# A change to a kernel

A Trainium2 kernel in Tile for eight cores. Each change is traced through the code before it is run; then its result is given, and at the end why.

## The inputs

From the reference program:

~~~python
kernel_name = 'mk_flamingo_gated_d2_seqx_r8_3512eb'
~~~

The reference program's inputs, by name, type and shape, before any split over the cores:

~~~text
x: bfloat16 [16, 128, 128]
ctx_1024: bfloat16 [16, 128, 128]
g_xattn: bfloat16 [2]
g_ffn: bfloat16 [2]
L0_xattn_w_q: bfloat16 [128, 128]
L0_xattn_b_q: bfloat16 [128]
L0_xattn_w_k: bfloat16 [128, 128]
L0_xattn_b_k: bfloat16 [128]
L0_xattn_w_v: bfloat16 [128, 128]
L0_xattn_b_v: bfloat16 [128]
L0_xattn_w_o: bfloat16 [128, 128]
L0_xattn_b_o: bfloat16 [128]
L0_ffn_gate_w: bfloat16 [128, 64]
L0_ffn_shared_gate_w: bfloat16 [128, 1]
L0_ffn_shared_gate_up_w: bfloat16 [128, 512]
L0_ffn_shared_down_w: bfloat16 [256, 128]
L0_ffn_expert_gate_up_w: bfloat16 [64, 128, 128]
L0_ffn_expert_down_w: bfloat16 [64, 64, 128]
L1_xattn_Wq: bfloat16 [128, 128]
L1_xattn_bq: bfloat16 [128]
L1_xattn_Wk: bfloat16 [128, 128]
L1_xattn_bk: bfloat16 [128]
L1_xattn_Wv: bfloat16 [128, 128]
L1_xattn_bv: bfloat16 [128]
L1_xattn_Wo: bfloat16 [128, 128]
L1_xattn_bo: bfloat16 [128]
L1_ffn_W: bfloat16 [128, 128]
L1_ffn_b: bfloat16 [128]
L1_ffn_V_r: bfloat16 [128, 32]
L1_ffn_C: bfloat16 [128, 32]
~~~

## The kernel

This version passes the check below.

~~~python
import numpy as np
import ml_dtypes
import concourse.bass as bass
import concourse.tile as tile
from concourse import mybir
BF = mybir.dt.bfloat16
F32 = mybir.dt.float32
U32 = mybir.dt.uint32
AF = mybir.ActivationFunctionType
ALU = mybir.AluOpType
AX = mybir.AxisListType
EPS = 1e-5
CS = float(1.0 / np.sqrt(8.0))
B3 = ("core_a", "core_b", "hbm")
def input_shard_spec():
    return {"x": (B3, None, None), "ctx_1024": (B3, None, None)}
def _consts():
    ident = np.eye(128, dtype=np.float32)
    upper = np.triu(np.ones((128, 128), np.float32))
    ones = np.ones((128, 128), np.float32)
    head = (np.arange(128)[:, None] // 16 == np.arange(8)[None, :]).astype(np.float32)
    return np.concatenate([ident, upper, ones, head], axis=1)
def kernel(tc, ins, outs):
    nc = tc.nc
    out = outs[0]
    mm = nc.tensor.matmul
    pools = []
    def pool(cm):
        pools.append(cm)
        return cm.__enter__()
    const = pool(tc.sbuf_pool(name="const", bufs=1))
    work = pool(tc.sbuf_pool(name="work", bufs=2))
    psum = pool(tc.psum_pool(name="psum", bufs=2))
    def ps(shape, dt, tag, name):
        return psum.tile(shape, dt, tag=tag, bufs={"s": 2, "t": 2, "m": 4}[tag], name=name)
    cf = _consts()
    consts_d = nc.inline_tensor(cf.astype(ml_dtypes.bfloat16), name="k_consts")
    rank_np = -(np.arange(8)[None, :] < np.arange(8)[:, None]).astype(np.float32)
    rank_d = nc.inline_tensor(rank_np, name="k_rank")
    def load(eng, name, shape, src):
        t = const.tile(shape, BF, name=name)
        eng.dma_start(out=t[:], in_=src)
        return t
    x = load(nc.sync, "x", [128, 2, 128], ins["x"].rearrange("b s d -> s b d"))
    cst = load(nc.scalar, "cst", [128, cf.shape[1]], consts_d[:])
    ctxt = load(nc.sync, "ctxt", [128, 2, 128], ins["ctx_1024"].rearrange("b s d -> s b d"))
    ident = cst[:, 0:128]
    upper_ones = cst[:, 128:384]
    headm = cst[:, 384:392]
    names = [dict(zip("qkvo", ("w_q", "w_k", "w_v", "w_o"))), dict(zip("qkvo", ("Wq", "Wk", "Wv", "Wo")))]
    bnames = [dict(zip("qkvo", ("b_q", "b_k", "b_v", "b_o"))), dict(zip("qkvo", ("bq", "bk", "bv", "bo")))]
    W = {}
    rows = {}
    brow = const.tile([1, 4, 128], BF, name="brow")
    def loadw(eng, n, l):
        W[n, l] = load(eng, f"w{n}{l}", [128, 128], ins[f"L{l}_xattn_{names[l][n]}"][:, :])
    def loadb(eng, n, l):
        src = ins[f"L{l}_xattn_{bnames[l][n]}"][:]
        if n in "qk":
            k = "qk".index(n) + 2 * l
            eng.dma_start(out=brow[:, k, :], in_=src.unsqueeze(0))
            rows[n, l] = brow[:, k, :]
        else:
            rows[n, l] = load(eng, f"b{n}{l}", [128, 128], src.partition_broadcast(128))
    loadw(nc.gpsimd, "k", 0)
    loadb(nc.gpsimd, "k", 0)
    loadw(nc.gpsimd, "q", 0)
    loadb(nc.gpsimd, "q", 0)
    gt = const.tile([128, 4], BF, name="gt")
    nc.sync.dma_start(out=gt[:, 0:2], in_=ins["g_xattn"][:].partition_broadcast(128))
    loadw(nc.sync, "v", 0)
    loadb(nc.sync, "v", 0)
    nc.sync.dma_start(out=gt[:, 2:4], in_=ins["g_ffn"][:].partition_broadcast(128))
    loadw(nc.sync, "o", 0)
    loadb(nc.sync, "o", 0)
    wg = const.tile([128, 65], BF, name="wg")
    nc.sync.dma_start(out=wg[:, 0:64], in_=ins["L0_ffn_gate_w"][:, :])
    nc.sync.dma_start(out=wg[:, 64:65], in_=ins["L0_ffn_shared_gate_w"][:, :])
    wgu = const.tile([128, 2, 64, 64], BF, name="wgu")
    def load_gu(c):
        for k2 in range(2):
            nc.sync.dma_start(
                out=wgu[:, k2, 16 * c : 16 * c + 16, :],
                in_=ins["L0_ffn_expert_gate_up_w"][16 * c : 16 * c + 16, :, 64 * k2 : 64 * k2 + 64].rearrange(
                    "e h f -> h e f"
                ),
            )
    for n in "kq":
        loadw(nc.sync, n, 1)
        loadb(nc.sync, n, 1)
    wsgu = load(nc.sync, "wsgu", [128, 512], ins["L0_ffn_shared_gate_up_w"][:, :])
    load_gu(0)
    load_gu(1)
    wsd = load(nc.sync, "wsd", [128, 2, 128], ins["L0_ffn_shared_down_w"].rearrange("(c p) h -> p c h", p=128))
    pid = nc.sync.partition_id()
    rmask = const.tile([64, 8], F32, name="rmask")
    nc.sync.dma_start(out=rmask[:], in_=rank_d[bass.ds(pid, 1), :].flatten().partition_broadcast(64))
    load_gu(2)
    for n in "vo":
        loadw(nc.sync, n, 1)
        loadb(nc.sync, n, 1)
    load_gu(3)
    wd = const.tile([128, 16, 2, 128], BF, name="wd")
    wdv = ins["L0_ffn_expert_down_w"].rearrange("(q e) (i r) h -> (e i) q (r h)", e=4, r=2)
    for c in range(2):
        nc.sync.dma_start(
            out=wd[:, 8 * c : 8 * c + 8].rearrange("p q r h -> p q (r h)"), in_=wdv[:, 8 * c : 8 * c + 8, :]
        )
    wf = load(nc.sync, "wf", [128, 128], ins["L1_ffn_W"][:, :])
    vr = load(nc.sync, "vr", [128, 32], ins["L1_ffn_V_r"][:, :])
    cr = load(nc.sync, "cr", [128, 32], ins["L1_ffn_C"][:, :])
    bf = load(nc.sync, "bf", [128, 128], ins["L1_ffn_b"][:].partition_broadcast(128))
    def ct(shape, dt, name):
        return const.tile(shape, dt, name=name)
    mhalf = ct([128, 2], F32, "mhalf")
    wpad = [ct([128, 2, 2, 8, 16], BF, f"wpad{l}") for l in range(2)]
    bpad = [ct([128, 2, 2, 8, 16], BF, f"bpad{l}") for l in range(2)]
    mpad = ct([128, 2, 2, 8, 16], BF, "mpad")
    v1 = [ct([128, 2, 16, 9], BF, f"v1_{l}") for l in range(2)]
    onesb = ct([128, 256], BF, "onesb")
    headm32 = ct([128, 8], F32, "headm32")
    identf = ct([128, 128], F32, "identf")
    wgf = ct([128, 65], F32, "wgf")
    tg = ct([128, 4], F32, "tg")
    tgbo = [ct([128, 128], F32, f"tgbo{l}") for l in range(2)]
    tgbf = ct([128, 128], F32, "tgbf")
    xp = ct([128, 2, 128], F32, "xp")
    x1 = ct([128, 2, 128], F32, "x1")
    x2 = ct([128, 2, 128], F32, "x2")
    x2p = ct([128, 2, 128], F32, "x2p")
    x3 = ct([128, 2, 128], F32, "x3")
    ctxT = ct([128, 256], BF, "ctxT")
    qT = [ct([128, 2, 2, 128], BF, f"qT{l}") for l in range(2)]
    kTm = [ct([128, 8, 2, 256], BF, f"kTm{l}") for l in range(2)]
    kTp = [ct([128, 2, 256], BF, f"kTp{l}") for l in range(2)]
    vec, act, pl_ = nc.vector, nc.scalar, nc.gpsimd
    flat = mpad[:].rearrange("p b g i d -> p (b g i d)")
    def zero(t):
        vec.memset(t[:].rearrange("p b g i d -> p (b g i d)").bitcast(U32), 0)
    def warm(n):
        for _ in range(n):
            pd = ps([128, 512], F32, "t", "pd")
            mm(pd[:], flat[:, 0:128], flat, start=True, stop=True)
    def stats(xt, mv, ve, name):
        st = work.tile([128, 6], F32, tag="st", bufs=4, name=f"st_{name}")
        vec.bn_stats(st[:], xt)
        vec.bn_aggr(mv, st[:])
        if ve is not None:
            vec.tensor_scalar(ve, mv[:, 1:2], EPS, None, ALU.add)
    def stat_tiles(name):
        return ct([128, 2, 2], F32, f"mv_{name}"), ct([128, 2], F32, f"ve_{name}"), ct([128, 2], F32, f"rs_{name}")
    def power(rs, ve, n):
        pl_.tensor_tensor(rs, ve, mhalf[:, 0:n], ALU.pow)
    def normed(xt, mv, rs, dt, name):
        xn = work.tile([128, 128], dt, tag=f"xn{'b' if dt == BF else 'f'}", bufs=4, name=f"xn_{name}")
        vec.tensor_scalar(xn[:], xt, mv[:, 0:1], rs, ALU.subtract, ALU.mult)
        return xn
    def tr(dst, src, tag="m", eng=None):
        pt = ps([src.shape[-1], 128], BF, tag, "pt")
        nc.tensor.transpose(pt[:], src, ident)
        if eng is vec:
            vec.tensor_copy(dst, pt[:])
        else:
            act.copy(dst, pt[:])
    def pad_row(l, n, eng):
        f = eng.copy if eng is act else eng.tensor_copy
        a = "qk".index(n)
        f(bpad[l][0:1, a, :, :, 0:8], rows[n, l].rearrange("p (g i d) -> p g i d", g=2, i=8))
    def pad_w(n):
        vec.tensor_copy(
            wpad[0][:, "qk".index(n), :, :, 0:8], W[n, 0][:].rearrange("p (g i d) -> p g i d", g=2, i=8)
        )
    def k_proj(l, g):
        pk = ps([128, 256], F32, "m", "pk")
        mm(pk[:], wpad[l][:, 1, g].rearrange("p i d -> p (i d)"), ctxT[:], start=True, stop=False)
        mm(pk[:], bpad[l][:, 1, g].rearrange("p i d -> p (i d)"), onesb[:], start=False, stop=True)
        return pk
    def v_proj(l, b):
        pv = ps([128, 16, 8], F32, "m", "pv")
        mm(pv[:], ctxT[:, 128 * b : 128 * b + 128], W["v", l][:], start=True, stop=True)
        vec.tensor_tensor(
            v1[l][:, b, :, 0:8], pv[:], rows["v", l][:].rearrange("p (h d) -> p h d", d=8), ALU.add
        )
    def q_proj(l, b, xn):
        xnT = work.tile([128, 128], BF, tag="xnT", bufs=2, name="xnT")
        tr(xnT[:], xn[:])
        for g in range(2):
            pq = ps([128, 128], F32, "m", "pq")
            mm(pq[:], wpad[l][:, 0, g].rearrange("p i d -> p (i d)"), xnT[:], start=True, stop=False)
            mm(pq[:], bpad[l][:, 0, g].rearrange("p i d -> p (i d)"), onesb[:, 0:128], start=False, stop=True)
            act.mul(qT[l][:, b, g, :], pq[:], CS)
    units = [(0, 0), (0, 1), (1, 0), (1, 1)]
    class Attn:
        def __init__(self, l, xres, xo):
            self.l, self.xres, self.xo = l, xres, xo
            self.po, self.qm, self.pT, self.sm = {}, {}, {}, {}
        def S(self, k):
            b, g = units[k // 2]
            hh = k % 2
            sm = ps([128, 4, 128], F32, "s", "sm")
            mm(
                sm[:],
                qT[self.l][:, b, g, :],
                kTm[self.l][:, 4 * hh : 4 * hh + 4, g, 128 * b : 128 * b + 128],
                start=True,
                stop=True,
            )
            self.sm[k] = sm
        def X(self, k):
            b, g = units[k // 2]
            hh = k % 2
            vec.tensor_reduce(mpad[:, b, g, 4 * hh : 4 * hh + 4, 8:9], self.sm[k][:], AX.X, ALU.max, negate=True)
        def M(self, u):
            b, g = units[u]
            pq = ps([128, 128], F32, "m", "pqm")
            mm(pq[:], ident, qT[self.l][:, b, g, :], start=True, stop=False)
            mm(pq[:], mpad[:, b, g].rearrange("p i d -> p (i d)"), ident, start=False, stop=True)
            self.qm[u] = work.tile([128, 128], BF, tag="qm", bufs=3, name="qm")
            act.copy(self.qm[u][:], pq[:])
        def T(self, k):
            b, g = units[k // 2]
            st = ps([128, 4, 128], F32, "t", "st")
            for i in range(4):
                mm(
                    st[:, i, :],
                    kTm[self.l][:, 4 * (k % 2) + i, g, 128 * b : 128 * b + 128],
                    self.qm[k // 2][:],
                    start=True,
                    stop=True,
                )
            self.pT[k] = work.tile([128, 4, 128], BF, tag="pT", bufs=3, name="pT")
            act.activation(self.pT[k][:], st[:], AF.Exp)
        def A(self, k):
            b, g = units[k // 2]
            if b not in self.po:
                self.po[b] = ps([128, 16, 9], F32, "m", f"po{b}")
            for i in range(4):
                h = 8 * g + 4 * (k % 2) + i
                mm(self.po[b][:, h, :], self.pT[k][:, i, :], v1[self.l][:, b, h, :], start=True, stop=True)
        def F(self, b):
            po = self.po[b]
            rc = work.tile([128, 16, 1], F32, tag="rc", name="rc")
            vec.reciprocal(rc[:], po[:, :, 8:9])
            self.on = work.tile([128, 16, 8], BF, tag="on", name="on")
            vec.tensor_tensor(self.on[:], po[:, :, 0:8], rc[:].to_broadcast([128, 16, 8]), ALU.mult)
        def G(self, b):
            oT = work.tile([128, 128], BF, tag="oT", name="oT")
            tr(oT[:], self.on[:].rearrange("p h d -> p (h d)"))
            self.pw = ps([128, 128], F32, "m", "pw")
            mm(self.pw[:], oT[:], W["o", self.l][:], start=True, stop=True)
        def R(self, b):
            l = self.l
            vec.scalar_tensor_tensor(self.xo[b], self.pw[:], tg[:, l : l + 1], self.xres[b], ALU.mult, ALU.add)
        def run(self, steps, extra=None):
            for step in steps.split():
                if step[0].islower():
                    extra[step]()
                else:
                    getattr(self, step[0])(int(step[1]))
    PIPE = "S0 S1 X0 X1 S2 M0 X2 S3 X3 S4 T0 T1 X4 S5 M1 A0 X5 S6 T2 A1 X6 S7 T3 M2 X7 A2 T4 A3 F0 T5 M3 A4 T6 G0 A5 T7 R0"
    E = mybir.EngineType
    order = tc.manual_schedule(engines={E.PE, E.DVE, E.Activation})
    order.__enter__()
    pl_.memset(mhalf[:], -0.5)
    pl_.memset(onesb[:], 1.0)
    pl_.memset(v1[0][:], 1.0)
    zero(mpad)
    zero(wpad[0])
    zero(bpad[0])
    vec.memset(bpad[0][0:1, 1, :, :, 8:9], 1.0)
    vec.tensor_copy(headm32[:], headm)
    warm(6)
    for b in range(2):
        tr(ctxT[:, 128 * b : 128 * b + 128], ctxt[:, b, :])
    mva, vea, rsa = stat_tiles("a0")
    for b in range(2):
        stats(x[:, b, :], mva[:, b], None, f"a0{b}")
    vec.tensor_scalar(vea[:], mva[:, :, 1], EPS, None, ALU.add)
    power(rsa[:], vea[:], 2)
    pad_w("k")
    pad_row(0, "k", act)
    pad_row(0, "q", act)
    warm(1)
    pk = [k_proj(0, g) for g in range(2)]
    act.copy(kTp[0][:, 0, :], pk[0][:])
    xn = [normed(x[:, b, :], mva[:, b], rsa[:, b : b + 1], BF, f"a0{b}") for b in range(2)]
    pad_w("q")
    warm(2)
    def mask0(i):
        vec.tensor_scalar(kTm[0][:, i, 0, :], kTp[0][:, 0, :], headm32[:, i : i + 1], None, ALU.mult)
    def mask0a(i):
        act.mul(kTm[0][:, i, 1, :], pk[1][:], headm32[:, i : i + 1])
    for i in range(4):
        mask0(i)
    q_proj(0, 0, xn[0])
    at0 = Attn(0, [xp[:, b, :] for b in range(2)], [x1[:, b, :] for b in range(2)])
    at0.S(0)
    for i in range(4, 8):
        mask0(i)
    at0.S(1)
    for i in range(4):
        mask0a(i)
    at0.X(0)
    warm(1)
    q_proj(0, 1, xn[1])
    for i in range(4, 8):
        mask0a(i)
    act.activation(tg[:], gt[:], AF.Tanh)
    at0.X(1)
    at0.S(2)
    v_proj(0, 0)
    v_proj(0, 1)
    pl_.tensor_scalar(tgbo[0][:], rows["o", 0][:], tg[:, 0:1], None, ALU.mult)
    pl_.tensor_tensor(xp[:], x[:], tgbo[0][:].unsqueeze(1).to_broadcast([128, 2, 128]), ALU.add)
    pl_.tensor_copy(identf[:], ident)
    pl_.tensor_copy(wgf[:], wg[:])
    at0.run(PIPE.split("S2 ")[1])
    cnts = ct([64, 8, 1], F32, "cnts")
    of = ct([128, 2, 128], BF, "of")
    every = ct([128, 2, 8, 128], BF, "every")
    hiT = ct([128, 256], BF, "hiT")
    xfT = ct([128, 256], F32, "xfT")
    mask = ct([128, 2, 64], BF, "mask")
    WT = ct([64, 256], BF, "WT")
    t8 = ct([128, 2, 8], F32, "t8")
    nm = ct([128, 2], F32, "nm")
    ex = ct([128, 2, 64], F32, "ex")
    mvf, vef, rsf = stat_tiles("f")
    xf = {}
    pf = {}
    pl = ps([128, 2, 65], F32, "m", "pl")
    def r_stat(b):
        stats(x1[:, b, :], mvf[:, b], vef[:, b : b + 1], f"f{b}")
        power(rsf[:, b : b + 1], vef[:, b : b + 1], 1)
    def r_norm(b):
        xf[b] = normed(x1[:, b, :], mvf[:, b], rsf[:, b : b + 1], F32, f"f{b}")
        pf[b] = ps([128, 128], F32, "s", "pxf")
        nc.tensor.transpose(pf[b][:], xf[b][:], identf[:])
        act.copy(xfT[:, 128 * b : 128 * b + 128], pf[b][:])
    def r_logit(b):
        mm(pl[:, b, :], xfT[:, 128 * b : 128 * b + 128], wgf[:], start=True, stop=True)
    def r_hi(b):
        vec.tensor_copy(hiT[:, 128 * b : 128 * b + 128], xfT[:, 128 * b : 128 * b + 128])
    def r_top(b):
        vec.max(t8[:, b, :], pl[:, b, 0:64])
        rep = work.tile([128, 64], F32, tag="rep", name="rep")
        vec.match_replace(rep[:], t8[:, b, :], pl[:, b, 0:64], -3.0e38)
        vec.tensor_tensor(mask[:, b, :], rep[:], pl[:, b, 0:64], ALU.not_equal)
        vec.tensor_scalar(nm[:, b : b + 1], t8[:, b, 0:1], -1.0, None, ALU.mult)
        act.activation(ex[:, b, :], pl[:, b, 0:64], AF.Exp, bias=nm[:, b : b + 1])
    def w1T(n):
        pt = ps([128, 128], BF, "t", "ptw")
        nc.tensor.transpose(pt[:], W[n, 1][:], ident)
        if n in "kq":
            act.copy(wpad[1][:, "qk".index(n), :, :, 0:8], pt[:].rearrange("p (g i d) -> p g i d", g=2, i=8))
        else:
            t = ct([128, 128], BF, f"wT{n}")
            act.copy(t[:], pt[:])
            W[n, 1] = t
    def mask1(i, eng):
        if eng is act:
            act.mul(kTm[1][:, i], kTp[1][:], headm32[:, i : i + 1])
        else:
            vec.tensor_scalar(kTm[1][:, i], kTp[1][:], headm32[:, i : i + 1], None, ALU.mult)
    pl_.memset(wpad[1][:], 0.0)
    pl_.memset(bpad[1][:], 0.0)
    pl_.memset(bpad[1][0:1, 1, :, :, 8:9], 1.0)
    pl_.memset(v1[1][:], 1.0)
    pad_row(1, "k", pl_)
    pad_row(1, "q", pl_)
    pl_.tensor_scalar(tgbo[1][:], rows["o", 1][:], tg[:, 1:2], None, ALU.mult)
    w1T("k")
    w1T("q")
    r_stat(0)
    at0.run("A6 A7 F1")
    r_norm(0)
    at0.G(1)
    for g in range(2):
        pk = k_proj(1, g)
        act.copy(kTp[1][:, g, :], pk[:])
    r_logit(0)
    at0.R(1)
    r_stat(1)
    r_hi(0)
    r_top(0)
    mask1(0, vec)
    mask1(1, act)
    r_norm(1)
    mask1(2, vec)
    r_logit(1)
    mask1(3, act)
    r_hi(1)
    mask1(4, vec)
    r_top(1)
    thz = ct([128, 2, 1], F32, "thz")
    act.activation(thz[:], pl[:, :, 64:65], AF.Tanh, scale=0.5)
    dumm = ct([128, 2], F32, "dumm")
    act.activation(dumm[:, 0:1], thz[:, 0, :], AF.Silu)
    mask1(5, vec)
    pp = ps([64, 256], F32, "s", "pp")
    mm(pp[:], mask[:, 0, :], upper_ones, start=True, stop=False)
    mm(pp[:, 128:256], mask[:, 1, :], upper_ones[:, 0:128], start=False, stop=True)
    mycnt = ct([64, 1], F32, "mycnt")
    posT = ct([64, 256], F32, "posT")
    em = ct([128, 2, 64], F32, "em")
    sm8 = ct([128, 2], F32, "sm8")
    rc8 = ct([128, 2], F32, "rc8")
    sg0 = ct([128, 2], F32, "sg0")
    sg = ct([128, 2], F32, "sg")
    pre = ct([64, 8], F32, "pre")
    thr0 = ct([64, 1], F32, "thr0")
    thr = ct([64, 1], F32, "thr")
    WL = ct([64, 256], BF, "WL")
    wbc = ct([128, 16, 256], BF, "wbc")
    wl_d = nc.dram_tensor("wl_scratch", [64, 256], BF)
    vec.tensor_copy(mycnt[:], pp[:, 255:256])
    with tc.collective(replica_groups=[list(range(8))], shared_outs=[cnts[:]], sems=1) as cc:
        (recv,) = cc.sems
        n = cc.remote_dma_broadcast_einops(cnts[:], mycnt[:], remote_sem=recv, repeat="R p f -> S p R f")
        cc.wait_inc(recv, n, acquire=[cnts[:]])
    hb = ct([128, 16, 2, 256], BF, "hb")
    hw = ct([128, 16, 2, 256], BF, "hw")
    gv = wgu[:].rearrange("p a (q e) (f r) -> p a q r (e f)", e=4, r=2)
    py = [ps([128, 128], F32, "m", f"py{b}") for b in range(2)]
    ash = ct([128, 2, 256], BF, "ash")
    xsh = ct([128, 2, 128], F32, "xsh")
    gu = {}
    def mm_gate(q):
        pg = ps([128, 2, 256], F32, "s", "pg")
        pu = ps([128, 2, 256], F32, "t", "pu")
        for r in range(2):
            w = wsgu[:, 128 * r : 128 * r + 128] if q < 0 else gv[:, 0, q, r]
            mm(pg[:, r, :], w, hiT[:], start=True, stop=True)
        for r in range(2):
            w = wsgu[:, 256 + 128 * r : 384 + 128 * r] if q < 0 else gv[:, 1, q, r]
            mm(pu[:, r, :], w, hiT[:], start=True, stop=True)
        gu[q] = [pg, pu]
    def silu(q):
        sl_ = work.tile([128, 2, 256], BF, tag="sil", bufs=3, name="sil")
        act.activation(sl_[:], gu[q][0][:], AF.Silu)
        if q % 2 == 1 and 0 < q < 14:
            us = work.tile([128, 2, 256], BF, tag="us", bufs=3, name="us")
            act.copy(us[:], gu[q][1][:])
            gu[q][1] = us
        gu[q][0] = sl_
    def prod(q):
        vec.tensor_tensor(ash[:] if q < 0 else hb[:, q], gu[q][0][:], gu[q][1][:], ALU.mult)
    def scale(q):
        e = pl_ if q % 3 == 1 else vec
        e.tensor_tensor(hw[:, q], hb[:, q], wbc[:, q, :].unsqueeze(1).to_broadcast([128, 2, 256]), ALU.mult)
    def down(q):
        for r in range(2):
            for b in range(2):
                mm(
                    py[b][:],
                    hw[:, q, r, 128 * b : 128 * b + 128],
                    wd[:, q, r, :],
                    start=(q == 0 and r == 0),
                    stop=(q == 15 and r == 1),
                )
    mm_gate(-1)
    mm_gate(0)
    silu(-1)
    silu(0)
    for b in range(2):
        vec.scalar_tensor_tensor(
            em[:, b], ex[:, b], 1.0, mask[:, b, :], ALU.mult, ALU.mult, accum_out=sm8[:, b : b + 1]
        )
    vec.reciprocal(rc8[:], sm8[:])
    for b in range(2):
        wtok = work.tile([128, 64], BF, tag="wtok", name="wtok")
        vec.tensor_scalar(wtok[:], em[:, b], rc8[:, b : b + 1], None, ALU.mult)
        tr(WT[:, 128 * b : 128 * b + 128], wtok[:])
    vec.tensor_copy(posT[:], pp[:])
    vec.tensor_scalar(sg0[:], thz[:, :, 0], 0.5, 0.5, ALU.mult, ALU.add)
    vec.tensor_scalar(sg[:], sg0[:], tg[:, 2:3], None, ALU.mult)
    prod(-1)
    vec.scalar_tensor_tensor(
        pre[:], cnts[:].rearrange("p r f -> p (r f)"), 1.0, rmask[:], ALU.mult, ALU.mult, accum_out=thr0[:]
    )
    vec.tensor_scalar(thr[:], thr0[:], 64.0, None, ALU.add)
    vec.scalar_tensor_tensor(WL[:], posT[:], thr[:, 0:1], WT[:], ALU.is_le, ALU.mult)
    nc.sync.dma_start(out=wl_d[:, :], in_=WL[:])
    for c in range(2):
        for e4 in range(4):
            src = wl_d[:, :].rearrange("(q e) t -> e q t", e=4)[e4][8 * c : 8 * c + 8]
            nc.sync.dma_start(
                out=wbc[32 * e4 : 32 * e4 + 32, 8 * c : 8 * c + 8, :], in_=src.partition_broadcast(32)
            )
    prod(0)
    psh = []
    def shared_down(b):
        psh.append(ps([128, 128], F32, "m", "psh"))
        for c in range(2):
            mm(psh[b][:], ash[:, c, 128 * b : 128 * b + 128], wsd[:, c, :], start=(c == 0), stop=(c == 1))
        vec.scalar_tensor_tensor(xsh[:, b, :], psh[b][:], sg[:, b : b + 1], x1[:, b, :], ALU.mult, ALU.add)
    vrT = ct([32, 128], BF, "vrT")
    crT = ct([32, 128], BF, "crT")
    weff = ct([128, 128], BF, "weff")
    def ffn_w():
        tr(vrT[:], vr[:])
        tr(crT[:], cr[:])
        pwf = ps([128, 128], F32, "m", "pwf")
        mm(pwf[:], wf[:], ident, start=True, stop=False)
        mm(pwf[:], vrT[:], crT[:], start=False, stop=True)
        act.copy(weff[:], pwf[:])
        pl_.tensor_scalar(tgbf[:], bf[:], tg[:, 3:4], None, ALU.mult)
    LAG = 10
    for q in range(1, 16):
        mm_gate(q)
        silu(q)
        prod(q)
        if q == 1:
            shared_down(0)
            shared_down(1)
        if q in (2, 3):
            mask1(4 + q, vec)
        if q == 4:
            w1T("v")
            w1T("o")
        if q in (5, 6):
            v_proj(1, q - 5)
        if q >= LAG:
            scale(q - LAG)
            down(q - LAG)
    act.activation(dumm[:, 1:2], gu[15][0][:, 0, 0:1], AF.Exp)
    ffn_w()
    for q in range(16 - LAG, 16):
        scale(q)
        down(q)
    for b in range(2):
        vec.scalar_tensor_tensor(x2[:, b, :], py[b][:], tg[:, 2:3], xsh[:, b, :], ALU.mult, ALU.add)
    mvb, veb, rsb = stat_tiles("a1")
    for b in range(2):
        stats(x2[:, b, :], mvb[:, b], None, f"a1{b}")
    vec.tensor_scalar(veb[:], mvb[:, :, 1], EPS, None, ALU.add)
    power(rsb[:], veb[:], 2)
    pl_.tensor_tensor(x2p[:], x2[:], tgbo[1][:].unsqueeze(1).to_broadcast([128, 2, 128]), ALU.add)
    xn = [normed(x2[:, b, :], mvb[:, b], rsb[:, b : b + 1], BF, f"a1{b}") for b in range(2)]
    q_proj(1, 0, xn[0])
    at1 = Attn(1, [x2p[:, b, :] for b in range(2)], [x3[:, b, :] for b in range(2)])
    at1.run("S0 S1")
    q_proj(1, 1, xn[1])
    at1.run(PIPE.split("S1 ")[1])
    mvg, veg, rsg = stat_tiles("g")
    x3p = {}
    with tc.collective(replica_groups=[list(range(8))], shared_outs=[every[:]], sems=2) as cc:
        def f_stat(b):
            stats(x3[:, b, :], mvg[:, b], veg[:, b : b + 1], f"g{b}")
            power(rsg[:, b : b + 1], veg[:, b : b + 1], 1)
            x3p[b] = work.tile([128, 128], F32, tag="x3p", name="x3p")
            pl_.tensor_tensor(x3p[b][:], x3[:, b, :], tgbf[:], ALU.add)
        def f_out(b):
            xn = normed(x3[:, b, :], mvg[:, b], rsg[:, b : b + 1], BF, f"g{b}")
            xnT = work.tile([128, 128], BF, tag="xnT", bufs=2, name="xnT")
            tr(xnT[:], xn[:])
            pf_ = ps([128, 128], F32, "m", "pf")
            mm(pf_[:], xnT[:], weff[:], start=True, stop=True)
            return pf_
        def f_send(b, pf_):
            vec.scalar_tensor_tensor(of[:, b, :], pf_[:], tg[:, 3:4], x3p[b][:], ALU.mult, ALU.add)
            n = cc.remote_dma_broadcast_einops(
                every[:, b], of[:, b, :], remote_sem=cc.sems[b], repeat="R p f -> S p R f"
            )
            cc.wait_inc(cc.sems[b], n, acquire=[every[:, b]])
            nc.sync.dma_start(out=out.rearrange("(r b) s d -> b s r d", r=8)[b], in_=every[:, b])
        f_stat(0)
        at1.run("A6 A7 F1")
        p0 = f_out(0)
        at1.run("G1")
        f_send(0, p0)
        at1.run("R1")
        f_stat(1)
        p1 = f_out(1)
        f_send(1, p1)
    order.__exit__(None, None, None)
    for cm in reversed(pools):
        cm.__exit__(None, None, None)
~~~

## The check

Each version is built for the chip and then run in the instruction-level simulator with its race detector on. The run must end, and the outputs must be finite and agree with the reference within bounds. A version can fail by a data race, a semaphore race, a deadlock, NaN or inf, wrong values, a read of memory that it has not written, or a refusal by the build. The simulator fills memory that was never written with NaN and refuses most reads of bytes that still belong to an earlier tile. Tile gives a tile its slot at its first write; tiles of one tag take their slots in the order in which the code first writes them, while other ready work may be reordered; a deadlock over slots is found when the kernel is built.

## Change 1, to the kernel above

~~~diff
--- before.py
+++ after.py
@@ -62,10 +62,10 @@
             rows[n, l] = brow[:, k, :]
         else:
             rows[n, l] = load(eng, f"b{n}{l}", [128, 128], src.partition_broadcast(128))
-    loadw(nc.gpsimd, "k", 0)
-    loadb(nc.gpsimd, "k", 0)
-    loadw(nc.gpsimd, "q", 0)
-    loadb(nc.gpsimd, "q", 0)
+    loadw(nc.scalar, "k", 0)
+    loadb(nc.sync, "k", 0)
+    loadw(nc.sync, "q", 0)
+    loadb(nc.sync, "q", 0)
     gt = const.tile([128, 4], BF, name="gt")
     nc.sync.dma_start(out=gt[:, 0:2], in_=ins["g_xattn"][:].partition_broadcast(128))
     loadw(nc.sync, "v", 0)
@@ -134,13 +134,13 @@
     kTm = [ct([128, 8, 2, 256], BF, f"kTm{l}") for l in range(2)]
     kTp = [ct([128, 2, 256], BF, f"kTp{l}") for l in range(2)]
     vec, act, pl_ = nc.vector, nc.scalar, nc.gpsimd
-    flat = mpad[:].rearrange("p b g i d -> p (b g i d)")
+    wz = ct([128, 512], BF, "wz")
     def zero(t):
         vec.memset(t[:].rearrange("p b g i d -> p (b g i d)").bitcast(U32), 0)
     def warm(n):
         for _ in range(n):
             pd = ps([128, 512], F32, "t", "pd")
-            mm(pd[:], flat[:, 0:128], flat, start=True, stop=True)
+            mm(pd[:], wz[:, 0:128], wz[:], start=True, stop=True)
     def stats(xt, mv, ve, name):
         st = work.tile([128, 6], F32, tag="st", bufs=4, name=f"st_{name}")
         vec.bn_stats(st[:], xt)
@@ -193,7 +193,7 @@
     class Attn:
         def __init__(self, l, xres, xo):
             self.l, self.xres, self.xo = l, xres, xo
-            self.po, self.qm, self.pT, self.sm = {}, {}, {}, {}
+            self.po, self.qm, self.pT, self.sm, self.st = {}, {}, {}, {}, {}
         def S(self, k):
             b, g = units[k // 2]
             hh = k % 2
@@ -215,8 +215,10 @@
             pq = ps([128, 128], F32, "m", "pqm")
             mm(pq[:], ident, qT[self.l][:, b, g, :], start=True, stop=False)
             mm(pq[:], mpad[:, b, g].rearrange("p i d -> p (i d)"), ident, start=False, stop=True)
+            self.pq = pq
+        def Q(self, u):
             self.qm[u] = work.tile([128, 128], BF, tag="qm", bufs=3, name="qm")
-            act.copy(self.qm[u][:], pq[:])
+            act.copy(self.qm[u][:], self.pq[:])
         def T(self, k):
             b, g = units[k // 2]
             st = ps([128, 4, 128], F32, "t", "st")
@@ -228,8 +230,10 @@
                     start=True,
                     stop=True,
                 )
+            self.st[k] = st
+        def E(self, k):
             self.pT[k] = work.tile([128, 4, 128], BF, tag="pT", bufs=3, name="pT")
-            act.activation(self.pT[k][:], st[:], AF.Exp)
+            act.activation(self.pT[k][:], self.st[k][:], AF.Exp)
         def A(self, k):
             b, g = units[k // 2]
             if b not in self.po:
@@ -257,64 +261,78 @@
                     extra[step]()
                 else:
                     getattr(self, step[0])(int(step[1]))
-    PIPE = "S0 S1 X0 X1 S2 M0 X2 S3 X3 S4 T0 T1 X4 S5 M1 A0 X5 S6 T2 A1 X6 S7 T3 M2 X7 A2 T4 A3 F0 T5 M3 A4 T6 G0 A5 T7 R0"
+    PIPE = (
+        "S2 X2 M0 Q0 S3 X3 S4 X4 T0 E0 T1 M1 Q1 E1 S5 X5 S6 X6 A0 T2 E2 M2 Q2 S7 X7 A1 T3 E3 A2 T4 E4 M3 Q3 A3 F0 "
+        "T5 E5 A4 T6 E6 G0 A5 T7 R0 E7"
+    )
     E = mybir.EngineType
-    order = tc.manual_schedule(engines={E.PE, E.DVE, E.Activation})
+    order = tc.manual_schedule(engines={E.PE, E.DVE, E.Activation, E.Pool})
     order.__enter__()
     pl_.memset(mhalf[:], -0.5)
     pl_.memset(onesb[:], 1.0)
     pl_.memset(v1[0][:], 1.0)
-    zero(mpad)
+    vec.memset(wz[:].bitcast(U32), 0)
     zero(wpad[0])
     zero(bpad[0])
     vec.memset(bpad[0][0:1, 1, :, :, 8:9], 1.0)
+    zero(mpad)
     vec.tensor_copy(headm32[:], headm)
     warm(6)
     for b in range(2):
         tr(ctxT[:, 128 * b : 128 * b + 128], ctxt[:, b, :])
     mva, vea, rsa = stat_tiles("a0")
-    for b in range(2):
-        stats(x[:, b, :], mva[:, b], None, f"a0{b}")
+    stats(x[:, 0, :], mva[:, 0], None, "a00")
+    stats(x[:, 1, :], mva[:, 1], None, "a01")
     vec.tensor_scalar(vea[:], mva[:, :, 1], EPS, None, ALU.add)
     power(rsa[:], vea[:], 2)
     pad_w("k")
     pad_row(0, "k", act)
-    pad_row(0, "q", act)
     warm(1)
     pk = [k_proj(0, g) for g in range(2)]
-    act.copy(kTp[0][:, 0, :], pk[0][:])
-    xn = [normed(x[:, b, :], mva[:, b], rsa[:, b : b + 1], BF, f"a0{b}") for b in range(2)]
+    pad_row(0, "q", act)
+    for g in range(2):
+        act.copy(kTp[0][:, g, :], pk[g][:])
     pad_w("q")
+    xn = {0: normed(x[:, 0, :], mva[:, 0], rsa[:, 0:1], BF, "a00")}
     warm(2)
-    def mask0(i):
-        vec.tensor_scalar(kTm[0][:, i, 0, :], kTp[0][:, 0, :], headm32[:, i : i + 1], None, ALU.mult)
-    def mask0a(i):
-        act.mul(kTm[0][:, i, 1, :], pk[1][:], headm32[:, i : i + 1])
+    def mask0(i, g, eng=None):
+        if eng is act:
+            act.mul(kTm[0][:, i, g, :], kTp[0][:, g, :], headm32[:, i : i + 1])
+        else:
+            vec.tensor_scalar(kTm[0][:, i, g, :], kTp[0][:, g, :], headm32[:, i : i + 1], None, ALU.mult)
     for i in range(4):
-        mask0(i)
+        mask0(i, 0)
     q_proj(0, 0, xn[0])
     at0 = Attn(0, [xp[:, b, :] for b in range(2)], [x1[:, b, :] for b in range(2)])
-    at0.S(0)
+    at0.run("S0")
     for i in range(4, 8):
-        mask0(i)
-    at0.S(1)
+        mask0(i, 0)
+    at0.run("S1 X0")
+    xn[1] = normed(x[:, 1, :], mva[:, 1], rsa[:, 1:2], BF, "a01")
     for i in range(4):
-        mask0a(i)
-    at0.X(0)
+        mask0(i, 1, act)
+    at0.run("X1")
     warm(1)
+    for i in range(4, 8):
+        mask0(i, 1)
+    at0.run(PIPE.split(" S4")[0])
     q_proj(0, 1, xn[1])
-    for i in range(4, 8):
-        mask0a(i)
     act.activation(tg[:], gt[:], AF.Tanh)
-    at0.X(1)
-    at0.S(2)
-    v_proj(0, 0)
-    v_proj(0, 1)
+    for b in range(2):
+        v_proj(0, b)
     pl_.tensor_scalar(tgbo[0][:], rows["o", 0][:], tg[:, 0:1], None, ALU.mult)
     pl_.tensor_tensor(xp[:], x[:], tgbo[0][:].unsqueeze(1).to_broadcast([128, 2, 128]), ALU.add)
     pl_.tensor_copy(identf[:], ident)
     pl_.tensor_copy(wgf[:], wg[:])
-    at0.run(PIPE.split("S2 ")[1])
+    pl_.memset(wpad[1][:], 0.0)
+    pl_.memset(bpad[1][:], 0.0)
+    pl_.memset(bpad[1][0:1, 1, :, :, 8:9], 1.0)
+    pl_.memset(v1[1][:], 1.0)
+    pl_.memset(kTm[1][:, 0:4], 0.0)
+    pl_.memset(kTm[1][:, 4:8], 0.0)
+    pad_row(1, "k", pl_)
+    pad_row(1, "q", pl_)
+    at0.run("S4" + PIPE.split(" S4")[1])
     cnts = ct([64, 8, 1], F32, "cnts")
     of = ct([128, 2, 128], BF, "of")
     every = ct([128, 2, 8, 128], BF, "every")
@@ -357,47 +375,35 @@
             t = ct([128, 128], BF, f"wT{n}")
             act.copy(t[:], pt[:])
             W[n, 1] = t
-    def mask1(i, eng):
-        if eng is act:
-            act.mul(kTm[1][:, i], kTp[1][:], headm32[:, i : i + 1])
-        else:
-            vec.tensor_scalar(kTm[1][:, i], kTp[1][:], headm32[:, i : i + 1], None, ALU.mult)
-    pl_.memset(wpad[1][:], 0.0)
-    pl_.memset(bpad[1][:], 0.0)
-    pl_.memset(bpad[1][0:1, 1, :, :, 8:9], 1.0)
-    pl_.memset(v1[1][:], 1.0)
-    pad_row(1, "k", pl_)
-    pad_row(1, "q", pl_)
-    pl_.tensor_scalar(tgbo[1][:], rows["o", 1][:], tg[:, 1:2], None, ALU.mult)
+    def mask1(i):
+        nc.sync.dma_start(out=kTm[1][16 * i : 16 * i + 16, i], in_=kTp[1][16 * i : 16 * i + 16])
     w1T("k")
     w1T("q")
     r_stat(0)
     at0.run("A6 A7 F1")
     r_norm(0)
     at0.G(1)
+    r_logit(0)
+    at0.R(1)
+    r_stat(1)
     for g in range(2):
         pk = k_proj(1, g)
         act.copy(kTp[1][:, g, :], pk[:])
-    r_logit(0)
-    at0.R(1)
-    r_stat(1)
+    for i in range(8):
+        mask1(i)
     r_hi(0)
     r_top(0)
-    mask1(0, vec)
-    mask1(1, act)
+    warm(3)
     r_norm(1)
-    mask1(2, vec)
     r_logit(1)
-    mask1(3, act)
     r_hi(1)
-    mask1(4, vec)
     r_top(1)
     thz = ct([128, 2, 1], F32, "thz")
     act.activation(thz[:], pl[:, :, 64:65], AF.Tanh, scale=0.5)
     dumm = ct([128, 2], F32, "dumm")
     act.activation(dumm[:, 0:1], thz[:, 0, :], AF.Silu)
-    mask1(5, vec)
-    pp = ps([64, 256], F32, "s", "pp")
+    pl_.tensor_scalar(tgbo[1][:], rows["o", 1][:], tg[:, 1:2], None, ALU.mult)
+    pp = ps([64, 256], F32, "m", "pp")
     mm(pp[:], mask[:, 0, :], upper_ones, start=True, stop=False)
     mm(pp[:, 128:256], mask[:, 1, :], upper_ones[:, 0:128], start=False, stop=True)
     mycnt = ct([64, 1], F32, "mycnt")
@@ -456,12 +462,8 @@
                     hw[:, q, r, 128 * b : 128 * b + 128],
                     wd[:, q, r, :],
                     start=(q == 0 and r == 0),
-                    stop=(q == 15 and r == 1),
+                    stop=(q == 10 and r == 1),
                 )
-    mm_gate(-1)
-    mm_gate(0)
-    silu(-1)
-    silu(0)
     for b in range(2):
         vec.scalar_tensor_tensor(
             em[:, b], ex[:, b], 1.0, mask[:, b, :], ALU.mult, ALU.mult, accum_out=sm8[:, b : b + 1]
@@ -470,7 +472,12 @@
     for b in range(2):
         wtok = work.tile([128, 64], BF, tag="wtok", name="wtok")
         vec.tensor_scalar(wtok[:], em[:, b], rc8[:, b : b + 1], None, ALU.mult)
-        tr(WT[:, 128 * b : 128 * b + 128], wtok[:])
+        tr(WT[:, 128 * b : 128 * b + 128], wtok[:], "m", vec)
+    mm_gate(-1)
+    mm_gate(0)
+    silu(-1)
+    silu(0)
+    mm_gate(1)
     vec.tensor_copy(posT[:], pp[:])
     vec.tensor_scalar(sg0[:], thz[:, :, 0], 0.5, 0.5, ALU.mult, ALU.add)
     vec.tensor_scalar(sg[:], sg0[:], tg[:, 2:3], None, ALU.mult)
@@ -484,7 +491,7 @@
     for c in range(2):
         for e4 in range(4):
             src = wl_d[:, :].rearrange("(q e) t -> e q t", e=4)[e4][8 * c : 8 * c + 8]
-            nc.sync.dma_start(
+            (nc.sync if e4 % 2 == 0 else nc.gpsimd).dma_start(
                 out=wbc[32 * e4 : 32 * e4 + 32, 8 * c : 8 * c + 8, :], in_=src.partition_broadcast(32)
             )
     prod(0)
@@ -505,29 +512,39 @@
         mm(pwf[:], vrT[:], crT[:], start=False, stop=True)
         act.copy(weff[:], pwf[:])
         pl_.tensor_scalar(tgbf[:], bf[:], tg[:, 3:4], None, ALU.mult)
-    LAG = 10
+    late = {10: [0], 11: [2, 1], 12: [3], 13: [4, 5], 14: [6], 15: [7, 8]}
     for q in range(1, 16):
-        mm_gate(q)
         silu(q)
+        if q < 15:
+            mm_gate(q + 1)
         prod(q)
         if q == 1:
             shared_down(0)
             shared_down(1)
-        if q in (2, 3):
-            mask1(4 + q, vec)
         if q == 4:
             w1T("v")
             w1T("o")
         if q in (5, 6):
             v_proj(1, q - 5)
-        if q >= LAG:
-            scale(q - LAG)
-            down(q - LAG)
+        if q == 12:
+            ffn_w()
+        if q in late:
+            for d in late[q]:
+                scale(d)
+            for d in late[q]:
+                if d % 3 != 1:
+                    down(d)
+            if q in (12, 14):
+                down({12: 1, 14: 4}[q])
     act.activation(dumm[:, 1:2], gu[15][0][:, 0, 0:1], AF.Exp)
-    ffn_w()
-    for q in range(16 - LAG, 16):
+    for q in (13, 9, 11, 12, 14, 15, 10):
         scale(q)
-        down(q)
+        if q % 3 != 1:
+            down(q)
+        if q == 11:
+            down(7)
+    down(13)
+    down(10)
     for b in range(2):
         vec.scalar_tensor_tensor(x2[:, b, :], py[b][:], tg[:, 2:3], xsh[:, b, :], ALU.mult, ALU.add)
     mvb, veb, rsb = stat_tiles("a1")
@@ -539,9 +556,10 @@
     xn = [normed(x2[:, b, :], mvb[:, b], rsb[:, b : b + 1], BF, f"a1{b}") for b in range(2)]
     q_proj(1, 0, xn[0])
     at1 = Attn(1, [x2p[:, b, :] for b in range(2)], [x3[:, b, :] for b in range(2)])
-    at1.run("S0 S1")
+    at1.run("S0 S1 X0 X1")
+    at1.run(PIPE.split(" M0")[0])
     q_proj(1, 1, xn[1])
-    at1.run(PIPE.split("S1 ")[1])
+    at1.run("M0" + PIPE.split(" M0")[1])
     mvg, veg, rsg = stat_tiles("g")
     x3p = {}
     with tc.collective(replica_groups=[list(range(8))], shared_outs=[every[:]], sems=2) as cc:
~~~

### Trace

1. Hunks in order, no judgement yet.
 - Loads: `w_k` moves to the scalar queue; `b_k`, `w_q`, `b_q` move to sync.
 - New `wz` [128,512] BF replaces `flat` in `warm` (tag "t").
 - `Attn`: `M` splits into `M`/`Q`, `T` into `T`/`E`; new `self.st`, `self.pq`.
 - New `PIPE`; Pool joins `manual_schedule`.
 - Prologue: `zero(mpad)` later; both `kTp[0]` halves are filled; the masks read SBUF; `xn` becomes a dict.
 - Pool memsets for layer 1 come earlier, plus zeros for `kTm[1]`; `mask1` becomes eight sync DMAs.
 - `k_proj(1)` moves; `warm(3)` is added; `tgbo[1]` moves; `pp` goes from "s" to "m".
 - `WT` copies move to DVE, ahead of the gates; `mm_gate(1)` is hoisted; half of the `wbc` loads go on gpsimd.
 - Expert loop: gates run one ahead; new `late` table, new tail, stop at q=10; `ffn_w` at q=12.
 - Layer 1 attention is split at `M0`.

2. Loads and `wz`. Each moved load keeps its destination and source, with BF on both sides, so no cast. `vec.memset(wz[:].bitcast(U32), 0)` covers 512 BF as 256 words and precedes `warm(6)`. `mpad` is still zeroed before the first `X0`, so `M`, which reads all 16 columns of each head, finds no unwritten bytes. The `pd` tiles have no reader and are free after their own matmul. `wz` adds 1 KiB per partition, a small growth.

3. Layer 0 operands. `S0`/`S1` need `qT` for b=0 and `kTm[0]` g=0, i 0-3 and 4-7 in turn; each one's mask loop precedes it. `S2` needs g=1, i 0-3, written by `mask0(i, 1, act)`; `S3` needs i 4-7, written by the DVE loop before the `S2 X2 M0 Q0 S3 X3` prefix. `kTp[0][:, 1]` is now written by `act.copy(kTp[0][:, g, :], pk[g][:])`. `S4` needs b=1, and `q_proj(0, 1, xn[1])` sits between prefix and remainder. `xn[1]` is defined after `X0`. `PIPE` holds " S4" once, so nothing is lost in the split.

4. PIPE data order. `M0` needs X0, X1; `M1` needs X2, X3; `M2` needs X4, X5; `M3` needs X6, X7: all earlier. `Q0` precedes T0, T1; `Q1` precedes T2, T3; `Q2` precedes T4, T5; `Q3` precedes T6, T7. `self.pq` is read by the `Q` directly after its `M`, so no other unit replaces it. Each `A` follows its `E`; `F0` follows A3; E7 precedes the later `A7`. The `G0` read of `self.on` comes before `F1` rebinds it.

5. Can the attention slots lock up? "s" has two: S2 waits X0, S3 X1, S4 X2, up to S7 on X5, each earlier on DVE. "t" has two: T2 waits E0, T3 waits E1, T7 waits E5, each earlier on Activation. `pT` has three: E3 waits A0, E4 A1, E6 A3, E7 A5, each earlier on PE. `qm` has three: Q3 waits T0 and T1. In "m", `po0` is held to F0 and `po1` to F1, with `pqm`, `pt` and `pw` short-lived. Every awaited release is earlier in the order; no cycle.

6. Pool in program order. Its stream is memsets, `power`, `tgbo[0]` (waits on `tg`, whose Tanh is already issued by Activation), `xp`, casts, layer 1 memsets, `pad_row`, then the `rsf` powers. None waits on an engine instruction that itself needs a later Pool instruction. `pad_row(1, ..., pl_)` touches SBUF only. The later `scale` on Pool reads `hb` and `wbc`, both SBUF. In the last collective, `f_send(0)` precedes the Pool power of `f_stat(1)`; every core sends part 0 before that point, so a wait placed on Pool would still be met. The engine that carries `wait_inc` is not printed.

7. `mask1` as DMA. `headm` is one exactly where p//16 == i, so the product is nonzero only on rows 16i to 16i+15. The DMA copies `kTp[1][16i:16i+16]`, shape [16,2,256], into `kTm[1][16i:16i+16, i]`, same shape: i=0 rows 0-15, i=3 rows 48-63, i=7 rows 112-127. Remaining rows come from the two Pool memsets, which cover i 0-3 and 4-7. Tile tracks memset against DMA and DMA against matmul. The leading dim alone steps partitions, as the Trainium skill's page "DMA: Bandwidth & Descriptors" demands. The values equal the masked product.

8. Router "m" slots with `pp`. After F1: `pt` and `pw` of G1, then `pl`, then `pk`, `pk`. `pw` is released by R1, which comes before the `pk` pair in DVE order, and `pt` by its copy. At `pp`, `pl` has finished or finishes at `thz`; `pp` then stays until `posT` while two `WT` transposes use other slots. The `WT` copy is [64,128] BF from PSUM to SBUF on VectorE, a legal read. At most one tensor operand of any added DVE instruction is in PSUM.

9. Hoisted `mm_gate(1)`. `pg(1)` needs `silu(-1)`, issued already. `pu(1)` needs `prod(-1)`, which comes later in the text. What stands before it on DVE: `posT`, `sg0`, `sg`; these need `pp`, `thz` and `tg`, none produced by `mm_gate(1)`. So PE waits and DVE proceeds. At q=1 `mm_gate(2)` needs `silu(0)` and, for `pu(2)`, either `prod(0)` or the copy in `silu(1)`; `prod(0)` stands behind the count exchange, which needs nothing from gate 2. At q=8, `pu(9)` waits for the copy in `silu(7)`. At q=14, `pu(15)` waits for the copy in `silu(13)`.

10. The tight place: `w1T` at q=4, with two "t" tiles already out. Live are `pu(4)` and `pu(5)`, because `mm_gate(5)` is now issued first. `ptw` for v takes the slot freed by `prod(4)`. Does `ptw` for o then need `pu(5)`, whose release is the `us` copy in `silu(5)`, behind o's own copy on Activation? With strict slot rotation that would be a cycle. Tile takes slots from a free pool: v's `ptw` is freed by its `act.copy`, which stands before o's, so o takes that slot. A strict rotation would also have locked the base, where `py0`, `py1` are live through `ffn_w` with three further "m" tiles. The suspicion closes on the free pool.

11. Expert tail by count. Downs in order: 0, 2, 3, 1, 5, 6, 4, 8, 9, 11, 7, 12, 14, 15, 13, 10: sixteen, each once. Scales: 0, 2, 1, 3, 4, 5, 6, 7, 8, 13, 9, 11, 12, 14, 15, 10: sixteen, each before its down. Start falls on q=0, r=0, the first write to each `py`; stop on q=10, the last. The two `py` tiles have separate banks, so one start does not clear the other's bits. `ffn_w` at q=12 holds two `py` slots and cycles three short tiles through the other two. `psh` and `pv` have drained by DVE.

12. `wbc` on two queues. `wl_d` is written on sync and read on sync and gpsimd. The Trainium skill's DMA page says that even one queue does not order two DMAs, so the same-queue reads already required a completion wait. Tile records the dependence and emits the wait; moving the reader to Pool changes the waiting sequencer. The eight destinations are disjoint quadrants and halves. The tracking of a raw `dram_tensor` is not shown in the code, which leaves some risk.

13. Layer 1. "S0 S1 X0 X1", then "S2 X2", then `q_proj(1, 1)`, then "M0 Q0 S3 ...": S4 still follows b=1's projection. `mpad` reuse waits on layer 0's `M` reads through tracking. Tail steps A6, A7, F1 follow E7.

14. Weighing. No cycle, unwritten read or wrong index was found. The riskiest new accesses are the o transpose in "t" at q=4, closed by the earlier `act.copy(t[:], pt[:])` of v, and the cross-queue read of `wl_d`, closed by dependence tracking. The forecast is a pass.

Verdict before the run: it passes the check (chance of passing: 79 in 100).

### Result

The version passed the check.

## Why change 1 passed

A near version read memory that it had not written, or went out of bounds:

~~~text
concourse.bass_interp.WorkerFailure: Worker process crashed during simulation: 1 (exit code 1), 2 (exit code 1), 3 (exit code 1), 4 (exit code 1), 5 (exit code 1), 6 (exit code 1), 7 (exit code 1), 8 (exit code 1)
Worker 1 raised RuntimeError: Attempt to read data for sbuf tensor hw_585 (id: 123) accessed memory that's uninitialized
(The other workers' errors are in this exception's `raised`, and on stderr.)
~~~

From that version to this one:

~~~diff
--- before.py
+++ after.py
@@ -535,6 +535,6 @@
                 if d % 3 != 1:
                     down(d)
-            if q > 11:
-                down(3 * (q - 12) + 1)
+            if q in (12, 14):
+                down({12: 1, 14: 4}[q])
     act.activation(dumm[:, 1:2], gu[15][0][:, 0, 0:1], AF.Exp)
     for q in (13, 9, 11, 12, 14, 15, 10):
@@ -542,4 +542,6 @@
         if q % 3 != 1:
             down(q)
+        if q == 11:
+            down(7)
     down(13)
     down(10)
~~~

The easiest place to break is the pairing of `scale` and `down`. `scale(d)` is the only writer of `hw[:, d]`, `down(d)` reads it on PE, and `manual_schedule` keeps PE, DVE and Pool in the order written. A `down` written ahead of its `scale` therefore has no earlier write to wait for. This rule comes from the code.

In the near version `if q > 11: down(3 * (q - 12) + 1)` gives `down(1)`, `down(4)`, `down(7)`, `down(10)` at q = 12, 13, 14, 15. `late` puts `scale(7)` at q = 15, and `scale(10)` comes only in the tail. So `down(7)` at q = 14 and `down(10)` at q = 15 read unwritten blocks. The message names `hw_585` as uninitialized but not the block; likely it is block 7, the first met. Block 10 would also have been added twice, since the tail still holds `down(10)` (not run).

Here `down({12: 1, 14: 4}[q])` follows `scale(1)` at q = 11 and `scale(4)` at q = 13. `if q == 11: down(7)` in the tail follows `scale(7)` at q = 15. The tail's `down(13)` and `down(10)` come after both scales. All 16 blocks are written, then read once.

On a chip. No chip run of this version is shown, and a pass in the simulator leaves that open.

The trace in hindsight. Step 11 decided it: recounted, its 16 downs and 16 scales are in the order given, each scale first. Step 5 is false at "E7 A5": with three `pT` buffers E7 reuses the slot of E4 and waits for A4, which is also earlier, so no cycle arises. Step 6 is false at "The engine that carries `wait_inc`": by default it executes nothing and holds no engine; later accesses to the `acquire` buffers wait. Step 8 is wrong at "in DVE order": the `pk` pair runs on PE and is copied by Activation, and R1 only stands before it in the text. Step 10 rested on an inference from the base about slot choice, step 12 on dependence tracking of `wl_d`. The pass settles both for the checker: the build found no slot deadlock and no race was reported. Step 14 ranked those above the `hw` order, where the near version broke.

To carry over. When the consumers of per-index blocks are reordered by a formula or table, list for every index the trip that writes the block and the trip that reads it. Check that the write comes first and that each index is accumulated once.
